# A change to a kernel

A Trainium2 kernel in Tile. Each change is traced through the code before it is run; then its result is given, and at the end why.

## The inputs

The reference program's inputs, by name, type and shape:

~~~text
x: float32 [16, 128, 32, 32]
L0_conv_gn_weight: float32 [128]
L0_conv_gn_bias: float32 [128]
L0_conv_w_qkv: float32 [384, 128]
L0_conv_w_out: float32 [128, 128]
L0_conv_b_out: float32 [128]
L0_ffn_sigma: float32 [16]
L0_ffn_phi: float32 [4096, 16]
L0_ffn_M_u: float32 [4, 3, 128, 128]
L0_ffn_M_phi_plus: float32 [4, 16, 128, 128]
L0_ffn_M_phi_minus: float32 [4, 16, 128, 128]
L0_ffn_log_weights: float32 [4]
L0_ffn_gumbel: float32 [4]
L1_conv_w1: float32 [128, 128, 3, 3]
L1_conv_w2: float32 [128, 128, 3, 3]
L1_conv_gamma1: float32 [128]
L1_conv_beta1: float32 [128]
L1_conv_mean1: float32 [128]
L1_conv_var1: float32 [128]
L1_conv_gamma2: float32 [128]
L1_conv_beta2: float32 [128]
L1_conv_mean2: float32 [128]
L1_conv_var2: float32 [128]
L1_ffn_gate_w: float32 [64, 128]
L1_ffn_gate_b: float32 [64]
L1_ffn_weight1: float32 [64, 129, 512]
L1_ffn_weight2: float32 [64, 513, 128]
~~~

## The kernel

This version passes the check below. Parts that the changes do not touch are left out, as marked.

~~~python
from contextlib import ExitStack
import concourse.bass as bass
import concourse.tile as tile
from concourse import mybir
from concourse.masks import make_identity
from concourse._compat import with_exitstack
F32 = mybir.dt.float32
AF = mybir.ActivationFunctionType
ALU = mybir.AluOpType
AX = mybir.AxisListType
PSUM = bass.MemoryType.PSUM
P = 128
B, C, H, W = 16, 128, 32, 32
N = H * W
NT = N // 128
HALF = 512
HEADS, DH = 4, 32
# ... lines 18 to 31 stand in the diff
MB = 8
E, HID = 64, 512
NHC = HID // P
TOPK = 8
NPAIR = B // 2
EG = 4
CG = 2 * B
HP = H + 2
(V_GNW, V_GNB, V_BOUT, V_G1, V_B1, V_M1, V_V1, V_G2, V_B2, V_M2, V_V2) = range(11)
@with_exitstack
def metaformer_kernel(ctx: ExitStack, tc: tile.TileContext, io: dict, out: bass.AP):
    nc = tc.nc
    xs = io["x"].rearrange("b c h w -> b c (h w)")
    outs = out.rearrange("b c h w -> b c (h w)")
    const = ctx.enter_context(tc.tile_pool(name="const", bufs=1))
    ident = const.tile([P, P], F32, name="ident")
# ... lines 48 to 58 left out
    xt = {}
# ... lines 60 to 82 left out
    def token_norm(dst, src, m, r):
        for j in range(NT):
            nc.vector.tensor_scalar(
                dst[:, j, :], src[:, j, :], m[:, j : j + 1], r[:, j : j + 1],
                ALU.subtract, ALU.mult,
            )
    def token_norm_act(work, dst, src, m, r):
        nm = work.tile([P, NT], F32, name="nm", tag="nm")
        nc.vector.scalar_tensor_tensor(nm, m, -1.0, r, ALU.mult, ALU.mult)
        for j in range(NT):
            nc.scalar.activation(
                dst[:, j, :], src[:, j, :], AF.Identity,
                bias=nm[:, j : j + 1], scale=r[:, j : j + 1],
            )
# ... lines 97 to 102 stand in the diff
    def interleave(sample, depth=2, every=5, beside=None):
        live, b, step = [], 0, 0
        while live or b < B:
            if b < B and len(live) < depth and step % every == 0:
                live.append(sample(b))
                b += 1
            step += 1
            for g in list(live):
                if next(g, live) is live:
                    live.remove(g)
            if beside is not None:
                next(beside, None)
# ... lines 115 to 128 stand in the diff
        soft = lconst.tile([P, NF], F32, name="soft")
        nc.vector.tensor_tensor(soft, lw[:, 0, :], lw[:, 1, :], ALU.add)
        st = lconst.tile([P, 8], F32, name="st")
        nc.vector.tensor_reduce(st[:, 0:1], soft, AX.X, ALU.max, negate=True)
        nc.scalar.activation(soft, soft, AF.Exp, bias=st[:, 0:1], accum_out=st[:, 1:2])
        nc.vector.reciprocal(st[:, 2:3], st[:, 1:2])
        nc.vector.tensor_scalar(soft, soft, st[:, 2:3], None, ALU.mult)
        nc.vector.tensor_reduce(st[:, 3:4], soft, AX.X, ALU.max)
        hard = lconst.tile([P, NF], F32, name="hard")
        nc.vector.tensor_scalar(hard, soft, st[:, 3:4], None, ALU.is_ge)
        nc.vector.memset(st[:, 4:5], 1.0)
        for i in range(NF):
            h = hard[:, i : i + 1]
            nc.vector.tensor_tensor(h, h, st[:, 4:5], ALU.mult)
            nc.vector.tensor_tensor(st[:, 4:5], st[:, 4:5], h, ALU.subtract)
# ... lines 144 to 150 stand in the diff
        sig = lconst.tile([P, 1], F32, name="sig")
        nc.sync.dma_start(sig, io["sigma"])
        nc.scalar.activation(sig, sig, AF.Sqrt)
        nc.scalar.activation(sig, sig, AF.Sqrt)
# ... lines 155 to 169 stand in the diff
            for b in range(2):
                load(b)
            wqk = aconst.tile([P, 2 * C], F32, name="wqk")
            nc.gpsimd.dma_start(wqk, io["w_qk"])
            wv = aconst.tile([P, C], F32, name="wv")
            nc.gpsimd.dma_start(wv, io["w_v"])
            wout = aconst.tile([P, C], F32, name="wout")
            nc.gpsimd.dma_start(wout, io["w_out"])
            mask = aconst.tile([P, P], F32, name="mask")
            nc.vector.memset(mask, 0.0)
            for h in range(HEADS):
                s = slice(h * DH, (h + 1) * DH)
                nc.vector.memset(mask[s, s], 1.0)
            mu = aconst.tile([P, NF, KU, C], F32, name="mu")
            nc.gpsimd.dma_start(mu, io["M_u"])
            nc.vector.tensor_scalar(mu[:, 0], mu[:, 0], wmix[:, 0:1], None, ALU.mult)
            for i in range(1, NF):
                nc.vector.scalar_tensor_tensor(
                    mu[:, i], mu[:, i], wmix[:, i : i + 1], mu[:, i - 1], ALU.mult, ALU.add
                )
            def big():
                return ps.tile([P, N], F32, name="big", tag="big", bufs=3)
            def attention(b):
                if b + 2 < B:
                    load(b + 2)
                xb = xt[b]
                pt = big().rearrange("p (j c) -> p j c", c=C)
                transpose_in(pt, xb)
                tok = work.tile([P, NT, C], F32, name="tok", tag="tok", bufs=3)
# ... lines 199 to 205 stand in the diff
                nc.vector.tensor_reduce(gt[:, NT:], gt[:, :NT], AX.X, ALU.add)
                yield
                pg = ps.tile([P, 1], F32, name="pg", tag="s")
                nc.tensor.matmul(pg, avg, gt[:, NT:], start=True, stop=True)
                ga = work.tile([P, 3], F32, name="ga", tag="ga")
                nc.vector.tensor_scalar(ga[:, 0:1], pg, 1.0 / NT, 1e-5, ALU.mult, ALU.add)
                rsqrt(ga[:, 1:2], ga[:, 0:1], ga[:, 2:3])
                nc.gpsimd.tensor_tensor(ga[:, 2:3], ga[:, 1:2], vec(V_GNW), ALU.mult)
                px = big()
                transpose_out(px, tok)
                xn = work.tile([P, N], F32, name="xn", tag="xn", bufs=3)
                nc.scalar.activation(xn, px, AF.Identity, bias=vec(V_GNB), scale=ga[:, 2:3])
                yield
                pk = big().rearrange("p (g d) -> p g d", d=DH)
                pkt = pk.rearrange("p (j h) d -> p j (h d)", h=HEADS)
                for j in range(NT):
# ... lines 222 to 225 left out
                ke = work.tile([P, NT * HEADS, DH], F32, name="ke", tag="ke")
                ket = ke.rearrange("p (j h) d -> p j (h d)", h=HEADS)
                ks = work.tile([P, 2, NT * HEADS], F32, name="ks", tag="ks")
                nc.vector.tensor_reduce(ks[:, 0, :], pk, AX.X, ALU.max)
                nc.vector.tensor_tensor(
                    ke, pk, ks[:, 0, :].unsqueeze(2).to_broadcast([P, NT * HEADS, DH]), ALU.subtract
# ... lines 232 to 248 left out
                pt = big().rearrange("p (j c) -> p j c", c=C)
# ... lines 250 to 262 left out
                yield
                pw = ps.tile([P, P], F32, name="pw", tag="s")
                nc.tensor.matmul(pw, cx, wout, start=True, stop=True)
                wy = work.tile([P, P], F32, name="wy", tag="wy")
                nc.vector.tensor_copy(wy, pw)
                yield
                pw = ps.tile([P, P], F32, name="pw", tag="s")
                nc.tensor.matmul(pw, wv, wy, start=True, stop=True)
                wt = work.tile([P, P], F32, name="wt", tag="wt")
                nc.vector.tensor_copy(wt, pw)
                yield
                py = big()
                for hf in range(2):
                    cs = slice(hf * HALF, (hf + 1) * HALF)
                    nc.tensor.matmul(py[:, cs], wt, xn[:, cs], start=True, stop=True)
# ... lines 278 to 286 stand in the diff
                token_norm_act(work, ub, ub, m, r)
                yield
# ... lines 289 to 295 stand in the diff
                    for tap in range(KU):
                        a = max(lo, tap)
                        nc.tensor.matmul(
                            pa[:, a:hi], mu[:, NF - 1 - si, tap, :], u[:, a - tap : hi - tap],
                            start=(tap == 0), stop=(tap == KU - 1),
                        )
                    if si == 2:
                        yield
                nc.vector.tensor_tensor(xb, pa, xb, ALU.add)
                nc.sync.dma_start(xd[b], xb)
            def filters():
                nc.sync.dma_start(wf, io["wf"])
                for m in range(EPR // MB):
                    es = slice(m * MB, (m + 1) * MB)
                    for i in range(NF):
                        mi = setup.tile([P, MB, C], F32, name="mi", tag="mi")
                        nc.sync.dma_start(mi, io["M_phi"][i, :, es, :])
                        yield
                        yield
                        if i == 0:
                            nc.vector.tensor_scalar(mst[:, es, :], mi, coef[:, 0:1], None, ALU.mult)
                        else:
# ... lines 318 to 489 stand in the diff
        es = slice(g * EG, (g + 1) * EG)
        w1t = pool.tile([P, EG, HID], F32, name="w1t", tag="w1t")
        nc.sync.dma_start(w1t, w1[es, 0:C, :].rearrange("e d h -> d e h"))
        w2t = pool.tile([P, EG, NHC, C], F32, name="w2t", tag="w2t")
        nc.sync.dma_start(
            w2t.rearrange("p e c o -> p e (c o)"),
            w2[es, 0:HID, :].rearrange("e (p c) o -> p e (c o)", c=NHC),
        )
        expert_weights[g] = w1t, w2t
    with ExitStack() as c1:
# ... lines 500 to 505 stand in the diff
            nc.sync.dma_start(cwn, io[f"w{n + 1}"])
            cw.append(cwn)
        gw = cconst.tile([P, E], F32, name="gw")
        nc.sync.dma_start(gw, io["gate_w"])
        gb = cconst.tile([P, 1], F32, name="gb")
        for j in range(2):
            nc.sync.dma_start(gb[j * E : (j + 1) * E, :], io["gate_b"])
            nc.sync.dma_start(b2[j * E : (j + 1) * E, :], w2[:, HID, :])
        nc.sync.dma_start(b1, w1[:, C, :])
        bn = cconst.tile([P, 2, 2], F32, name="bn")
        for n, (g_, b_, m_, v_) in enumerate(((V_G1, V_B1, V_M1, V_V1), (V_G2, V_B2, V_M2, V_V2))):
            sc, sh = bn[:, n, 0:1], bn[:, n, 1:2]
            nc.scalar.activation(sc, vec(v_), AF.Sqrt, bias=eps5)
            nc.vector.reciprocal(sc, sc)
            nc.vector.tensor_tensor(sc, sc, vec(g_), ALU.mult)
# ... lines 521 to 523 left out
        for n in range(2):
            for i in range(2):
                pt = cconst.tile([P, HP, HP], F32, name=f"pad{n}{i}", tag=f"pad{n}{i}")
                nc.gpsimd.memset(pt, 0.0)
                pad[n].append(pt)
        def rows(t, hf):
            return t[:, 1 + hf * 16 : 1 + hf * 16 + 16, 1 : 1 + W]
        def conv(src, wt, hf):
            pc = ps.tile([P, 16, W], F32, name="pcv", tag="cv", bufs=3)
            for tap in range(9):
                dy, dx = divmod(tap, 3)
                nc.tensor.matmul(
                    pc, wt[:, tap, :],
                    src[:, hf * 16 + dy : hf * 16 + dy + 16, dx : dx + W],
                    start=(tap == 0), stop=(tap == 8),
                )
            return pc
        def big():
# ... lines 542 to 553 stand in the diff
            nc.scalar.copy(tok, pt)
            m, q, r = token_stats(work, pt, 1e-6)
            yield
            token_norm(tok, tok, m, r)
            yield
            px = big()
            transpose_out(px, tok)
            nc.scalar.copy(p1[:, 1 : 1 + H, 1 : 1 + W], px.rearrange("p (h w) -> p h w", w=W))
            yield
            for hf in range(2):
                pc = conv(p1, cw[0], hf)
                nc.scalar.activation(
                    rows(p2, hf), pc, AF.Relu, bias=bn[:, 0, 1:2], scale=bn[:, 0, 0:1]
                )
                yield
# ... lines 569 to 578 left out
            pt = tokens(big())
# ... lines 580 to 587 left out
            pu = big()
# ... lines 589 to 592 left out
            if j == 0:
                lgs[pr] = work.tile([P, N], F32, name="lg", tag="lg")
            lg = lgs[pr]
            js = slice(j * E, (j + 1) * E)
            pl = big()
            for hf in range(2):
                cs = slice(hf * HALF, (hf + 1) * HALF)
# ... lines 600 to 603 left out
            yield
            top = work.tile([P, TOPK], F32, name="top", tag="top")
            nc.vector.max(top, lg)
            lr = work.tile([P, N], F32, name="lr", tag="lr", bufs=1)
            nc.vector.match_replace(lr, top, lg, -3.0e38)
            nc.vector.tensor_tensor(lr, lg, lr, ALU.not_equal)
            ss = work.tile([P, 3], F32, name="ss", tag="ss")
            nc.vector.tensor_scalar(ss[:, 0:1], top[:, 0:1], -1.0, None, ALU.mult)
# ... lines 612 to 620 stand in the diff
            gtt = work.tile([P, NT, P], F32, name="gtt", tag="lr", bufs=1)
            nc.scalar.copy(gtt, pg)
            yield
            pp = ps.tile([P, C], F32, name="pp", tag="s", bufs=1)
            for i in range(NT):
                for jj in range(2):
                    es = slice(jj * E, (jj + 1) * E)
                    nc.tensor.matmul(
                        pp[es, :], gtt[:, i, es], toks[b - 1 + jj][:, i, :],
                        start=(i == 0), stop=(i == NT - 1), skip_group_check=True,
                    )
            pl = work.tile([P, C], F32, name="pl", tag="pl")
            nc.vector.tensor_copy(pl, pp)
            yield
            pp = ps.tile([P, P], F32, name="ppt", tag="s", bufs=1)
            nc.tensor.transpose(pp, pl, ident)
# ... lines 637 to 643 stand in the diff
    ed = edram.tile([E, CG, C], F32, name="ed")
# ... lines 645 to 651 stand in the diff
            ph = ps.tile([P, HID], F32, name="ph", tag="ph")
            for i in range(EG):
                e = g * EG + i
                nc.tensor.matmul(
                    ph[i * CG : (i + 1) * CG, :],
                    pooled[:, e : e + 2, :].rearrange("p e b -> p (e b)"), w1t[:, i, :],
                    start=True, stop=False, skip_group_check=True,
                )
            for i in range(EG):
                e = g * EG + i
                nc.tensor.matmul(
                    ph[i * CG : (i + 1) * CG, :], ident[0:E, e : e + 1].to_broadcast([E, CG]), b1,
                    start=False, stop=True, skip_group_check=True,
                )
            hs = work.tile([P, HID], F32, name="hs", tag="hs")
            nc.scalar.activation(hs, ph, AF.Gelu)
            return hs
        def output(g, hs):
            w2t = expert_weights[g][1]
            hv = hs.rearrange("q (p c) -> q c p", c=NHC)
            pt = ps.tile([P, NHC, P], F32, name="pht", tag="pht")
            for c in range(NHC):
                nc.tensor.transpose(pt[:, c, :], hv[:, c, :], ident)
            ht = work.tile([P, NHC, P], F32, name="ht", tag="ht")
            nc.vector.tensor_copy(ht, pt)
            po = ps.tile([P, C], F32, name="peo", tag="peo")
            for c in range(NHC):
                for i in range(EG):
                    cg = slice(i * CG, (i + 1) * CG)
                    nc.tensor.matmul(
                        po[cg, :], ht[:, c, cg], w2t[:, i, c, :],
                        start=(c == 0), stop=(c == NHC - 1), skip_group_check=True,
                    )
            og = work.tile([P, C], F32, name="og", tag="og")
            nc.vector.tensor_copy(og, po)
# ... lines 687 to 701 stand in the diff
            nc.sync.dma_start(
                ob[j * E : (j + 1) * E],
                ed[:, :B, :].rearrange("e (q j) o -> j e q o", j=2)[j],
            )
        nc.vector.tensor_tensor(ob, ob, b2.unsqueeze(1).to_broadcast([P, NPAIR, C]), ALU.add)
    with ExitStack() as f1:
        ps = f1.enter_context(tc.tile_pool(name="fps", bufs=4, space=PSUM))
        for pr in range(NPAIR):
            py = [ps.tile([P, N], F32, name=f"pfy{j}", tag="pfy") for j in range(2)]
            for hf in range(2):
                cs = slice(hf * HALF, (hf + 1) * HALF)
                for j in range(2):
                    js = slice(j * E, (j + 1) * E)
                    nc.tensor.matmul(
                        py[j][:, cs], ob[js, pr, :], gates[pr][js, cs], start=True, stop=True
# ... lines 717 to 721 left out
def layout(inputs):
    import numpy as np
    f = {k: np.asarray(v) for k, v in inputs.items()}
    a = {
# ... lines 726 to 729 left out
        "sigma": np.tile(f["L0_ffn_sigma"], P // K).reshape(P, 1),
# ... lines 731 to 735 left out
        "w1": f["L1_conv_w1"].transpose(1, 2, 3, 0).reshape(C, 9, C),
        "w2": f["L1_conv_w2"].transpose(1, 2, 3, 0).reshape(C, 9, C),
        "gate_w": f["L1_ffn_gate_w"].T,
        "gate_b": f["L1_ffn_gate_b"].reshape(E, 1),
        "weight1": f["L1_ffn_weight1"],
        "weight2": f["L1_ffn_weight2"],
        "vecs": np.stack(
# ... lines 743 to 746 left out
                    "L1_conv_gamma1", "L1_conv_beta1", "L1_conv_mean1", "L1_conv_var1",
                    "L1_conv_gamma2", "L1_conv_beta2", "L1_conv_mean2", "L1_conv_var2",
                )
            ],
# ... lines 751 to 770 stand in the diff
    from concourse.bass_utils import run_bass_kernel_spmd as _run
    nc = _bacc.Bacc("TRN2", target_bir_lowering=False, num_devices=1)
    arrays, io = {}, {}
    for name, a in layout(inputs).items():
        arrays[f"in_{name}"] = a
        io[name] = nc.dram_tensor(
            f"in_{name}", a.shape, mybir.dt.from_np(a.dtype), kind="ExternalInput"
        ).ap()
    out = nc.dram_tensor("out_0", (B, C, H, W), F32, kind="ExternalOutput").ap()
    with tile.TileContext(nc) as tc:
        metaformer_kernel(tc, io, out)
    r = _run(nc, [arrays], core_ids=[0])
    return r.results[0]["out_0"]
~~~

## The check

Each version is built for the chip and then run in the instruction-level simulator with its race detector on. The run must end, and the outputs must be finite and agree with the reference within bounds. A version can fail by a data race, a semaphore race, a deadlock, NaN or inf, wrong values, a read of memory that it has not written, or a refusal by the build. The simulator fills memory that was never written with NaN and refuses most reads of bytes that still belong to an earlier tile. Tile gives a tile its slot at its first write; tiles of one tag take their slots in the order in which the code first writes them, while other ready work may be reordered; a deadlock over slots is found when the kernel is built.

## Change 1, to the kernel above

~~~diff
--- before.py
+++ after.py
@@ -18,14 +18,12 @@
 SCALE = DH ** -0.5
 K, KU, NF = 16, 3, 4
 SEGS = [(0, 128), (128, 256), (256, 512), (512, 1024)]
-L = 256
-NBLK = N // L
+NQ = 8
+NM = NQ // 2
 NCH = 16
 JL = 8
-CB = 2 * JL
-CW = 2 * CB
-NQ = 4
-QC = NCH // NQ
+CW = 2 * NM * 2 * JL
+ROT = 0.5 ** 0.5
 KR = 2 * K
 RG = P // KR
 EPR = P // RG
@@ -97,6 +95,9 @@
     def transpose_in(pt, src):
         for j in range(NT):
             nc.tensor.transpose(pt[:, j, :], src[:, j * P : (j + 1) * P], ident)
+    def transpose_in_classes(pt, src):
+        for q in range(NQ):
+            nc.tensor.transpose(pt[:, q, :], src.rearrange("c (s q) -> c q s", q=NQ)[:, q], ident)
     def transpose_out(pt, src):
         for j in range(NT):
             nc.tensor.transpose(pt[:, j * P : (j + 1) * P], src[:, j, :], ident)
@@ -115,14 +116,13 @@
         if beside is not None:
             for _ in beside:
                 pass
+    dram = ctx.enter_context(tc.tile_pool(name="dram", bufs=1, space=bass.MemoryType.DRAM))
+    seg = const.tile([P, NF], F32, name="seg")
     with ExitStack() as l0:
-        dram = l0.enter_context(tc.tile_pool(name="dram", bufs=1, space=bass.MemoryType.DRAM))
         lconst = l0.enter_context(tc.tile_pool(name="lconst", bufs=1))
-        u0 = l0.enter_context(ExitStack())
-        upool = u0.enter_context(tc.tile_pool(name="upool", bufs=1, side="right"))
         xd = [dram.tile([P, N], F32, name=f"xd{b}", tag=f"xd{b}") for b in range(B)]
-        vd = [dram.tile([P, CB, NBLK, 3, B], F32, name=f"vd{c}", tag=f"vd{c}") for c in range(NCH)]
-        yd = [dram.tile([P, P, C], F32, name=f"yd{jh}", tag=f"yd{jh}") for jh in range(2)]
+        vd = dram.tile([B, P, NCH, CW], F32, name="vd", tag="vd")
+        yd = dram.tile([2 * NM, P, 2, B, C], F32, name="yd", tag="yd")
         lw = lconst.tile([P, 2, NF], F32, name="lw")
         nc.sync.dma_start(lw[:, 0, :], bass.AP(io["log_weights"].tensor, 0, [[0, P], [1, NF]]))
         nc.sync.dma_start(lw[:, 1, :], bass.AP(io["gumbel"].tensor, 0, [[0, P], [1, NF]]))
@@ -144,7 +144,6 @@
         wmix = lconst.tile([P, NF], F32, name="wmix")
         nc.vector.tensor_tensor(wmix, hard, soft, ALU.subtract)
         nc.vector.tensor_tensor(wmix, wmix, soft, ALU.add)
-        seg = lconst.tile([P, NF], F32, name="seg")
         nc.vector.tensor_copy(seg[:, 0:1], hard[:, 0:1])
         for i in range(1, NF):
             nc.vector.tensor_tensor(seg[:, i : i + 1], seg[:, i - 1 : i], hard[:, i : i + 1], ALU.add)
@@ -155,15 +154,64 @@
         coef = lconst.tile([P, NF], F32, name="coef")
         nc.vector.tensor_scalar(coef, wmix, sig, None, ALU.mult)
         mst = lconst.tile([P, EPR, C], F32, name="mst")
-        ph = lconst.tile([P, NBLK, NCH, CW], F32, name="ph")
-        wf = upool.tile([P, 2, NCH, CW], F32, name="wf")
-        utok = {}
+        ph = lconst.tile([P, NCH, CW], F32, name="ph")
         with ExitStack() as a0:
             aconst = a0.enter_context(tc.tile_pool(name="aconst", bufs=1))
             xpool = a0.enter_context(tc.tile_pool(name="xpool", bufs=6))
             setup = a0.enter_context(tc.tile_pool(name="setup", bufs=2))
             work = a0.enter_context(tc.tile_pool(name="awork", bufs=2))
             ps = a0.enter_context(tc.tile_pool(name="aps", bufs=2, space=PSUM))
+            wf = aconst.tile([P, NQ, 2 * P], F32, name="wf")
+            wfm = aconst.tile([P, NQ // 2, 2 * P], F32, name="wfm")
+            def class_values(parity, values):
+                pe = big().rearrange("p (i w) -> p i w", i=NM)
+                for i, q in enumerate((0, 2, 4, 6)):
+                    values(q + parity, pe[:, i])
+                t = work.tile([P, 2, 2 * P], F32, name="et", tag="et")
+                nc.scalar.copy(t, pe[:, 2:])
+                ab = work.tile([P, 2, 2, 2, P], F32, name=f"ab{parity}", tag=f"ab{parity}")
+                a, b = (ab[:, i].rearrange("p q r j -> p q (r j)") for i in range(2))
+                nc.vector.tensor_tensor(a, pe[:, :2], t, ALU.add)
+                if parity:
+                    ts = work.tile([P, 2, 2 * P], F32, name="ets", tag="ets")
+                    nc.scalar.mul(ts, pe[:, 2:], ROT)
+                    nc.vector.scalar_tensor_tensor(
+                        b.rearrange("p q w -> p (q w)"),
+                        pe[:, :2].rearrange("p q w -> p (q w)"), ROT,
+                        ts.rearrange("p q w -> p (q w)"), ALU.mult, ALU.subtract,
+                    )
+                else:
+                    nc.vector.tensor_tensor(b, pe[:, :2], t, ALU.subtract)
+                return ab
+            def butterflies(eng, ab, out, parity):
+                def dst(m, r):
+                    return out[:, :, parity, m, r, :]
+                def pair(m):
+                    return out[:, :, parity, m].rearrange("p c r j -> p r c j")
+                def split(t):
+                    return t.rearrange("p (c j) -> p c j", j=JL)
+                def split2(t):
+                    return t.rearrange("p r (c j) -> p r c j", j=JL)
+                a0, a2, b0, b2 = ab[:, 0, 0], ab[:, 0, 1], ab[:, 1, 0], ab[:, 1, 1]
+                eng.tensor_tensor(pair(0), split2(a0), split2(a2), ALU.add)
+                if parity == 0:
+                    eng.tensor_tensor(pair(2), split2(a0), split2(a2), ALU.subtract)
+                    for m, r, op in ((1, 0, ALU.add), (1, 1, ALU.subtract),
+                                     (3, 0, ALU.subtract), (3, 1, ALU.add)):
+                        eng.tensor_tensor(dst(m, r), split(b0[:, r]), split(b2[:, 1 - r]), op)
+                    return
+                eng.tensor_tensor(dst(2, 0), split(a0[:, 1]), split(a2[:, 1]), ALU.subtract)
+                eng.tensor_tensor(dst(2, 1), split(a2[:, 0]), split(a0[:, 0]), ALU.subtract)
+                sd = work.tile([P, 2, 2, P], F32, name="sd", tag="sd")
+                eng.tensor_tensor(sd[:, 0], ab[:, 1, :, 0], ab[:, 1, :, 1], ALU.add)
+                eng.tensor_tensor(sd[:, 1], ab[:, 1, :, 1], ab[:, 1, :, 0], ALU.subtract)
+                (s1, s3), (d1, d3) = ((split(sd[:, i, q]) for q in range(2)) for i in range(2))
+                eng.tensor_tensor(dst(1, 0), s1, d3, ALU.add)
+                eng.tensor_tensor(dst(1, 1), d1, s3, ALU.subtract)
+                eng.tensor_tensor(dst(3, 0), d1, s3, ALU.add)
+                eng.tensor_tensor(dst(3, 1), d3, s1, ALU.subtract)
+            def spectrum_tile():
+                return work.tile([P, NCH, 2, NM, 2, JL], F32, name="xf", tag="xf")
             def load(b):
                 xt[b] = xpool.tile([P, N], F32, name=f"x{b}", tag="x")
                 nc.sync.dma_start(xt[b], xs[b])
@@ -199,7 +247,7 @@
                 nc.scalar.copy(tok, pt)
                 m, q, r = token_stats(work, pt, 1e-6)
                 yield
-                token_norm(tok, tok, m, r)
+                token_norm_act(work, tok, tok, m, r)
                 gt = work.tile([P, NT + 1], F32, name="gt", tag="gt")
                 nc.vector.scalar_tensor_tensor(gt[:, :NT], q, 1.0 / C, r, ALU.mult, ALU.mult)
                 nc.vector.tensor_tensor(gt[:, :NT], gt[:, :NT], r, ALU.mult)
@@ -278,9 +326,8 @@
                 nc.vector.scalar_tensor_tensor(xb, py, vec(V_BOUT), xb, ALU.add, ALU.add)
                 yield
                 pt = big().rearrange("p (j c) -> p j c", c=C)
-                transpose_in(pt, xb)
-                ub = upool.tile([P, NT, C], F32, name=f"ut{b}", tag=f"ut{b}")
-                utok[b] = ub
+                transpose_in_classes(pt, xb)
+                ub = work.tile([P, NT, C], F32, name="ub", tag="ub")
                 nc.scalar.copy(ub, pt)
                 m, q, r = token_stats(work, pt, 1e-5)
                 yield
@@ -289,7 +336,24 @@
                 pu = big()
                 transpose_out(pu, ub)
                 u = work.tile([P, N], F32, name="u", tag="u")
-                nc.scalar.copy(u, pu)
+                nc.scalar.copy(
+                    u.rearrange("p (s q) -> p q s", q=NQ), pu.rearrange("p (q s) -> p q s", q=NQ)
+                )
+                yield
+                xf = spectrum_tile()
+                for parity in range(2):
+                    ab = class_values(
+                        parity,
+                        lambda q, dst: nc.tensor.matmul(
+                            dst, ub[:, q, :], wf[:, q, :], start=True, stop=True
+                        ),
+                    )
+                    butterflies(nc.vector if parity else nc.gpsimd, ab, xf, parity)
+                    yield
+                nc.sync.dma_start(
+                    vd[b].rearrange("p c w -> p (c w)"),
+                    xf.rearrange("p c x m r j -> p (c x m r j)"),
+                )
                 yield
                 pa = big()
                 for si, (lo, hi) in enumerate(SEGS):
@@ -318,172 +382,109 @@
                             nc.vector.scalar_tensor_tensor(
                                 mst[:, es, :], mi, coef[:, i : i + 1], mst[:, es, :], ALU.mult, ALU.add
                             )
-                wfm = setup.tile([P, 2, NCH, CW], F32, name="wfm", tag="wfm", bufs=1)
-                nc.sync.dma_start(wfm, io["wfm"])
-                for p in range(NBLK):
-                    phi = setup.tile([P, 2, 2, P], F32, name="phi", tag="phi")
-                    nc.sync.dma_start(phi, io["phi"][:, p])
+                nc.vector.tensor_scalar(wfm, wf[:, 1::2, :], -1.0, None, ALU.mult)
+                phi = setup.tile([P, NQ, 2, P], F32, name="phi", tag="phi", bufs=1)
+                nc.sync.dma_start(phi, io["phi"])
+                yield
+                def values(q, dst):
+                    for sgn in range(2):
+                        w = wfm[:, q // 2, :] if sgn and q % 2 else wf[:, q, :]
+                        nc.tensor.matmul(
+                            dst, phi[:, q, sgn, :], w, start=(sgn == 0), stop=(sgn == 1)
+                        )
+                xf = spectrum_tile()
+                for parity in range(2):
+                    butterflies(nc.vector, class_values(parity, values), xf, parity)
                     yield
-                    yield
-                    pp = ps.tile([P, NCH, CW], F32, name="pph", tag="s")
-                    for h in range(2):
-                        for sgn, w in enumerate((wf, wfm)):
-                            nc.tensor.matmul(
-                                pp, phi[:, h, sgn, :], w[:, h], start=(h == 0 and sgn == 0),
-                                stop=(h == 1 and sgn == 1),
-                            )
-                    nc.scalar.copy(ph[:, p], pp)
+                half = CW // 2
+                e, o = (xf[:, :, i].rearrange("p c m r j -> p c (m r j)") for i in range(2))
+                nc.vector.tensor_tensor(ph[:, :, :half], e, o, ALU.add)
+                nc.vector.tensor_tensor(ph[:, :, half:], e, o, ALU.subtract)
             interleave(attention, 4, 4, filters())
-        wi = l0.enter_context(tc.tile_pool(name="wipool", bufs=1)).tile(
-            [P, 3, 2, 2, L], F32, name="wi"
-        )
-        nc.sync.dma_start(wi[:, 0], io["wi"])
-        for v, s in ((2, 3), (1, 2)):
-            nc.vector.tensor_scalar(wi[:, v], wi[:, 0], seg[:, NF - 1 - s : NF - s], None, ALU.mult)
-        nc.vector.tensor_scalar(
-            wi[:, 0, :, :, P:], wi[:, 0, :, :, P:], seg[:, NF - 2 : NF - 1], None, ALU.mult
-        )
-        with ExitStack() as f0:
-            vpool = f0.enter_context(tc.tile_pool(name="vpool", bufs=2))
-            psu = f0.enter_context(tc.tile_pool(name="psu", bufs=3, space=PSUM))
-            raw = []
-            for i in range(2):
-                r = vpool.tile([P, NBLK, QC, 2, CB], F32, name=f"raw{i}", tag=f"raw{i}", bufs=1)
-                nc.gpsimd.memset(r, 0.0)
-                raw.append(r)
-            for q in range(NQ):
-                v = vpool.tile([P, QC, CB, NBLK, 3, B], F32, name="v", tag="v")
-                for b in range(B):
-                    pu = psu.tile([P, NBLK, QC, 2, CB], F32, name="pu", tag="pu")
-                    for n in range(NBLK):
-                        for h in range(2):
-                            nc.tensor.matmul(
-                                pu[:, n].rearrange("p c r j -> p (c r j)"),
-                                utok[b][:, 2 * n + h, :],
-                                wf[:, h, q * QC : (q + 1) * QC, :].rearrange("p c w -> p (c w)"),
-                                start=(h == 0), stop=(h == 1),
-                            )
-                    r = raw[b % 2]
-                    nc.scalar.copy(r[:, 1:], pu[:, : NBLK - 1])
-                    vb = v.rearrange("p c j n k b -> p n c j k b")[:, :, :, :, :, b]
-                    nc.vector.tensor_tensor(
-                        vb[:, :, :, :, 1], pu[:, :, :, 0, :], r[:, :, :, 1, :], ALU.subtract
-                    )
-                    nc.vector.tensor_tensor(
-                        vb[:, :, :, :, 2], pu[:, :, :, 1, :], r[:, :, :, 0, :], ALU.add
-                    )
-                    nc.scalar.mul(vb[:, :, :, :, 0], vb[:, :, :, :, 2], -1.0)
-                for cl in range(QC):
-                    nc.sync.dma_start(vd[q * QC + cl], v[:, cl])
-        u0.close()
         with ExitStack() as g0:
             gpl = g0.enter_context(tc.tile_pool(name="gpl", bufs=2))
             cpl = g0.enter_context(tc.tile_pool(name="cpl", bufs=2))
-            psg = g0.enter_context(tc.tile_pool(name="psg", bufs=1, space=PSUM))
-            psy = g0.enter_context(tc.tile_pool(name="psy", bufs=4, space=PSUM))
+            psg = g0.enter_context(tc.tile_pool(name="psg", bufs=3, space=PSUM))
+            psy = g0.enter_context(tc.tile_pool(name="psy", bufs=2, space=PSUM))
             gs, vs = {}, {}
-            NB = EPR // 4
+            NB = EPR // 2
             def begin(c):
-                gs[c] = gpl.tile([P, NBLK, 2, CB, C], F32, name="g", tag="g")
-                vs[c] = cpl.tile([P, CB, NBLK, 3, B], F32, name="vc", tag="vc")
-                nc.sync.dma_start(vs[c], vd[c])
+                gs[c] = gpl.tile([P, CW, C], F32, name="g", tag="g")
+                xc = cpl.tile([P, B, 2, NM, 2, JL], F32, name="xc", tag="xc", bufs=1)
+                nc.sync.dma_start(
+                    xc.rearrange("p b x m r j -> p b (x m r j)"),
+                    vd.rearrange("b p c w -> p b c w")[:, :, c, :],
+                )
+                v = cpl.tile([P, 2 * NM * JL, 3, B], F32, name="v", tag="v")
+                vs[c] = v
+                vv = v.rearrange("p (x m j) k b -> p x k b m j", x=2, m=NM)
+                for r in range(2):
+                    for x, op in enumerate((ALU.add, ALU.subtract)):
+                        nc.gpsimd.tensor_tensor(
+                            vv[:, x, 1 + r], xc[:, :, 0, :, r, :], xc[:, :, 1, :, r, :], op
+                        )
+                nc.gpsimd.tensor_scalar(v[:, :, 0, :], v[:, :, 2, :], -1.0, None, ALU.mult)
             def generate(c, q):
-                pg = [psg.tile([P, 2, 4, NBLK, CW], F32, name=f"pg{i}", tag=f"pg{i}") for i in range(2)]
-                for i in range(4):
+                pg = psg.tile([P, RG, 2, CW], F32, name="pg", tag="pg")
+                for i in range(2):
                     for r in range(RG):
                         rs = slice(r * KR, (r + 1) * KR)
                         nc.tensor.matmul(
-                            pg[r // 2][:, r % 2, i], mst[rs, 4 * q + i, :], ph[rs, :, c, :],
-                            start=True, stop=True,
+                            pg[:, r, i], mst[rs, 2 * q + i, :], ph[rs, c, :], start=True, stop=True,
                         )
-                gv = gs[c].rearrange("p n r j (g q i) -> p q (n r j) g i", g=RG, q=NB)[:, q]
-                for i in range(2):
-                    src = pg[i].rearrange("p g i n w -> p (n w) g i")
-                    dst = gv[:, :, 2 * i : 2 * i + 2, :]
-                    if i == 0:
-                        nc.scalar.copy(dst, src)
-                    else:
-                        nc.vector.tensor_copy(dst, src)
-            def multiply(c, k, py, fresh):
+                dst = gs[c].rearrange("p w (g q i) -> p q w g i", g=RG, q=NB)[:, q]
+                src = pg.rearrange("p g i w -> p w g i")
+                if q % 2:
+                    nc.vector.tensor_copy(dst, src)
+                else:
+                    nc.scalar.copy(dst, src)
+            def multiply(c, m, x, py, fresh):
                 g, v = gs[c], vs[c]
-                queues = [[] for _ in range(NBLK)]
-                for jh in range(2):
-                    for n in range(NBLK):
-                        grp = NBLK - 1 - n if jh else n
-                        jj = jh * JL + k
-                        out = py[grp * 2 * B : (grp + 1) * 2 * B, k % 2, jh, :]
-                        for p in range(n + 1):
-                            for ri in range(2):
-                                queues[grp].append((
-                                    out,
-                                    v[:, jj, n - p, 1 - ri : 3 - ri, :].rearrange("p k b -> p (k b)"),
-                                    g[:, p, ri, jj, :],
-                                    p == 0 and ri == 0, p == n and ri == 1,
-                                ))
-                for step in range(len(queues[0])):
-                    for grp in range(NBLK):
-                        out, lhs, rhs, first, last = queues[grp][step]
-                        st = grp not in fresh
-                        fresh.add(grp)
-                        nc.tensor.matmul(
-                            out, lhs, rhs, start=st, stop=last, skip_group_check=True,
-                        )
+                for kl in range(JL // RG):
+                    for ri in range(2):
+                        for grp in range(RG):
+                            jl = RG * kl + grp
+                            rows = slice(grp * 2 * B, (grp + 1) * 2 * B)
+                            nc.tensor.matmul(
+                                py[rows, x, kl, :],
+                                v[:, (x * NM + m) * JL + jl, 1 - ri : 3 - ri, :]
+                                .rearrange("p k b -> p (k b)"),
+                                g[:, ((x * NM + m) * 2 + ri) * JL + jl, :],
+                                start=(grp not in fresh), stop=(ri == 1), skip_group_check=True,
+                            )
+                            fresh.add(grp)
             begin(0)
             for q in range(NB):
                 generate(0, q)
             for c in range(NCH):
                 if c + 1 < NCH:
                     begin(c + 1)
-                ys = cpl.tile([P, 2, JL, C], F32, name="ys", tag="ys")
-                for k in range(JL):
-                    if c + 1 < NCH:
-                        generate(c + 1, k)
-                    if k % 2 == 0:
-                        py = psy.tile([P, 2, 2, C], F32, name="py", tag="py")
-                        fresh = set()
-                    multiply(c, k, py, fresh)
-                    if k % 2 == 1:
-                        dst = ys[:, :, k - 1 : k + 1, :].rearrange("p h k e -> p k h e")
-                        if k % 4 == 1:
-                            nc.scalar.copy(dst, py)
-                        else:
-                            nc.vector.tensor_copy(dst, py)
-                for jh in range(2):
+                ys = cpl.tile([P, 2, NM, JL // RG, C], F32, name="ys", tag="ys")
+                for m in range(NM):
+                    py = psy.tile([P, 2, JL // RG, C], F32, name="py", tag="py")
+                    fresh = set()
+                    for x in range(2):
+                        if c + 1 < NCH:
+                            for q in range(2):
+                                generate(c + 1, 4 * m + 2 * x + q)
+                        multiply(c, m, x, py, fresh)
+                    t = cpl.tile([P, JL // RG, C], F32, name="yt", tag="yt")
+                    nc.scalar.copy(t, py[:, 1])
+                    nc.vector.tensor_tensor(ys[:, 0, m], py[:, 0], t, ALU.add)
+                    nc.vector.tensor_tensor(ys[:, 1, m], py[:, 0], t, ALU.subtract)
+                for kl in range(JL // RG):
+                    j0 = c * JL + kl * RG
                     nc.sync.dma_start(
-                        yd[jh][c * JL : (c + 1) * JL].rearrange("j p e -> p j e"), ys[:, jh]
+                        yd[:, j0 : j0 + RG].rearrange("x g r b e -> (g r b) x e"),
+                        ys.rearrange("p x m k e -> p k (x m) e")[:, kl],
                     )
-        xpool = ctx.enter_context(tc.tile_pool(name="xpool2", bufs=1, side="right"))
-        with ExitStack() as i0:
-            ypl = i0.enter_context(tc.tile_pool(name="ypl", bufs=3))
-            psi = i0.enter_context(tc.tile_pool(name="psi", bufs=3, space=PSUM))
-            for b in range(B):
-                xt[b] = xpool.tile([P, N], F32, name=f"x{b}", tag=f"x{b}")
-                nc.sync.dma_start(xt[b], xd[b])
-            for b in range(B):
-                yt = ypl.tile([P, 2, NBLK, 2, C], F32, name="yt", tag="yt")
-                for jh in range(2):
-                    nc.sync.dma_start(
-                        yt[:, jh],
-                        yd[jh].rearrange("j (n r b) e -> j b n r e", n=NBLK, r=2)[:, b],
-                    )
-                px = psi.tile([P, N], F32, name="px", tag="px")
-                for n in range(NBLK):
-                    for jh in range(2):
-                        for ri in range(2):
-                            nc.tensor.matmul(
-                                px[:, n * L : (n + 1) * L],
-                                yt[:, jh, NBLK - 1 - n if jh else n, ri, :],
-                                wi[:, min(n, 2), jh, ri, :],
-                                start=(jh == 0 and ri == 0), stop=(jh == 1 and ri == 1),
-                            )
-                nc.vector.tensor_tensor(xt[b], px, xt[b], ALU.add)
+    xpool = ctx.enter_context(tc.tile_pool(name="xpool2", bufs=1, side="right"))
     gpool = ctx.enter_context(tc.tile_pool(name="gpool", bufs=1))
-    gates = []
+    gd = [dram.tile([P, N], F32, name=f"gd{pr}", tag=f"gd{pr}") for pr in range(NPAIR)]
     pooled = gpool.tile([P, E + 1, B], F32, name="pooled")
     nc.vector.memset(pooled[:, E, :], 0.0)
     b1 = gpool.tile([E, HID], F32, name="b1")
     b2 = gpool.tile([P, C], F32, name="b2")
-    wexp = ctx.enter_context(tc.tile_pool(name="wexp", bufs=1))
     w1, w2 = io["weight1"], io["weight2"]
     expert_weights = {}
     def load_experts(pool, g):
@@ -500,6 +501,11 @@
         cconst = c1.enter_context(tc.tile_pool(name="cconst", bufs=1))
         work = c1.enter_context(tc.tile_pool(name="cwork", bufs=2))
         ps = c1.enter_context(tc.tile_pool(name="cps", bufs=2, space=PSUM))
+        wi = cconst.tile([P, NQ, 2, P], F32, name="wi")
+        nc.sync.dma_start(wi, io["wi"])
+        for si, (lo, hi) in enumerate(SEGS[1:], 1):
+            w = wi[:, :, :, lo // NQ : hi // NQ]
+            nc.vector.tensor_scalar(w, w, seg[:, NF - 1 - si : NF - si], None, ALU.mult)
         cw = []
         for n in range(2):
             cwn = cconst.tile([P, 9, C], F32, name=f"cw{n}", tag=f"cw{n}")
@@ -542,12 +548,73 @@
             return ps.tile([P, N], F32, name="big", tag="big", bufs=2)
         def tokens(t):
             return t.rearrange("p (j c) -> p j c", c=C)
+        yts = {}
+        def load(b):
+            xt[b] = xpool.tile([P, N], F32, name=f"x{b}", tag=f"x{b}")
+            nc.sync.dma_start(xt[b], xd[b])
+            yts[b] = work.tile([P, 2, NM, 2, C], F32, name="y", tag="y")
+            for r in range(2):
+                nc.sync.dma_start(
+                    yts[b].rearrange("p x m r e -> p r (x m) e")[:, r],
+                    yd.rearrange("x j r b e -> b r j x e")[b, r],
+                )
+        def classes(z, y):
+            def flat(t):
+                return t.rearrange("p r e -> p (r e)")
+            g = nc.gpsimd
+            a = y[:, 0].rearrange("p m r e -> p m (r e)")
+            zf = z.rearrange("p q r e -> p q (r e)")
+            g.tensor_tensor(zf[:, 1:4:2], a[:, :2], a[:, 2:], ALU.add)
+            g.tensor_tensor(zf[:, 5:8:2], a[:, :2], a[:, 2:], ALU.subtract)
+            g.tensor_tensor(zf[:, 0], zf[:, 1], zf[:, 3], ALU.add)
+            g.tensor_tensor(zf[:, 4], zf[:, 1], zf[:, 3], ALU.subtract)
+            for q, r, op in ((2, 0, ALU.subtract), (2, 1, ALU.add),
+                             (6, 0, ALU.add), (6, 1, ALU.subtract)):
+                g.tensor_tensor(z[:, q, r], z[:, 5, r], z[:, 7, 1 - r], op)
+            v = nc.vector
+            b = y[:, 1]
+            t = work.tile([P, 2, 2, C], F32, name="zc", tag="zc", bufs=1)
+            for i, r, op in ((0, 0, ALU.subtract), (0, 1, ALU.add),
+                             (1, 0, ALU.add), (1, 1, ALU.subtract)):
+                v.tensor_tensor(t[:, i, r], b[:, 0, r], b[:, 2, 1 - r], op)
+            sd = work.tile([P, 2, 2, C], F32, name="zs", tag="zs", bufs=1)
+            v.tensor_tensor(sd[:, 0], b[:, 1::2, 0], b[:, 1::2, 1], ALU.add)
+            v.tensor_tensor(sd[:, 1], b[:, 1::2, 0], b[:, 1::2, 1], ALU.subtract)
+            d = work.tile([P, 2, 2, C], F32, name="zd", tag="zd", bufs=1)
+            v.tensor_tensor(d[:, 0, 0], sd[:, 1, 0], sd[:, 0, 1], ALU.subtract)
+            v.tensor_tensor(d[:, 0, 1], sd[:, 0, 0], sd[:, 1, 1], ALU.add)
+            v.tensor_tensor(d[:, 1, 0], sd[:, 1, 0], sd[:, 0, 1], ALU.add)
+            v.tensor_tensor(d[:, 1, 1], sd[:, 0, 0], sd[:, 1, 1], ALU.subtract)
+            for q, sc in ((1, ROT), (5, -ROT)):
+                v.scalar_tensor_tensor(
+                    zf[:, q], flat(d[:, 0]), sc, flat(t[:, 0]), ALU.mult, ALU.add
+                )
+            for q, r, sc in ((3, 0, -ROT), (3, 1, ROT), (7, 0, ROT), (7, 1, -ROT)):
+                v.scalar_tensor_tensor(
+                    z[:, q, r], d[:, 1, 1 - r], sc, t[:, 1, r], ALU.mult, ALU.add
+                )
+        load(0)
         toks = {}
         lgs = {}
         def convolve_and_route(b):
-            xb = xt[b]
             pr, j = divmod(b, 2)
             p1, p2 = pad[0][b % 2], pad[1][b % 2]
+            if b + 1 < B:
+                load(b + 1)
+            xb = xt[b]
+            z = work.tile([P, NQ, 2, C], F32, name="z", tag="z", bufs=1)
+            classes(z, yts.pop(b))
+            yield
+            px = big()
+            for q in range(NQ):
+                for r in range(2):
+                    nc.tensor.matmul(
+                        px[:, q * P : (q + 1) * P], z[:, q, r, :], wi[:, q, r, :],
+                        start=(r == 0), stop=(r == 1),
+                    )
+            xv = xb.rearrange("p (s q) -> p q s", q=NQ)
+            nc.vector.tensor_tensor(xv, px.rearrange("p (q s) -> p q s", q=NQ), xv, ALU.add)
+            yield
             pt = tokens(big())
             transpose_in(pt, xb)
             tok = work.tile([P, NT, C], F32, name="tok", tag="tok")
@@ -612,9 +679,9 @@
             nc.scalar.activation(lg, lg, AF.Exp, bias=ss[:, 0:1], accum_out=ss[:, 1:2])
             yield
             nc.vector.reciprocal(ss[:, 2:3], ss[:, 1:2])
-            gt = gpool.tile([P, N], F32, name=f"gt{pr}", tag=f"gt{pr}")
-            gates.append(gt)
+            gt = work.tile([P, N], F32, name="gt", tag="gt")
             nc.vector.scalar_tensor_tensor(gt, lg, ss[:, 2:3], lr, ALU.mult, ALU.mult)
+            nc.sync.dma_start(gd[pr], gt)
             yield
             pg = tokens(big())
             transpose_in(pg, gt)
@@ -637,7 +704,6 @@
             nc.vector.tensor_copy(
                 pooled[:, :E, 2 * pr : 2 * pr + 2], pp.rearrange("p (j e) -> p e j", j=2)
             )
-        load_experts(wexp, 0)
         interleave(convolve_and_route, 4, 4)
     epool = ctx.enter_context(tc.tile_pool(name="epool", bufs=1))
     edram = ctx.enter_context(tc.tile_pool(name="edram", bufs=1, space=bass.MemoryType.DRAM))
@@ -645,7 +711,7 @@
     ob = epool.tile([P, NPAIR, C], F32, name="ob")
     with ExitStack() as e1:
         work = e1.enter_context(tc.tile_pool(name="ework", bufs=2))
-        wexp2 = e1.enter_context(tc.tile_pool(name="wexp2", bufs=4))
+        wexp2 = e1.enter_context(tc.tile_pool(name="wexp2", bufs=5))
         ps = e1.enter_context(tc.tile_pool(name="eps", bufs=2, space=PSUM))
         def hidden(g):
             w1t = expert_weights[g][0]
@@ -687,15 +753,20 @@
             nc.gpsimd.dma_start(
                 ed[g * EG : (g + 1) * EG].rearrange("e b o -> (e b) o"), og
             )
-        for g in range(1, 5):
+        for g in range(5):
             load_experts(wexp2, g)
+        gates = []
+        for pr in range(NPAIR):
+            gt = epool.tile([P, N], F32, name=f"gt{pr}", tag=f"gt{pr}")
+            nc.sync.dma_start(gt, gd[pr])
+            gates.append(gt)
         last = None
         for g in range(E // EG):
             hs = hidden(g)
             if last is not None:
                 output(g - 1, last)
                 if g + 4 < E // EG:
-                    load_experts(wexp if (g + 4) % 5 == 0 else wexp2, g + 4)
+                    load_experts(wexp2, g + 4)
             last = hs
         output(E // EG - 1, last)
         for j in range(2):
@@ -751,20 +822,16 @@
             axis=1,
         ),
     }
-    taps = f["L0_ffn_phi"][:N].reshape(NBLK, 2, P, K).transpose(2, 0, 1, 3)
-    phi = np.zeros((P, NBLK, 2, 2, RG, 2, K), np.float32)
-    for s in range(2):
-        phi[:, :, :, s, :, s, :] = taps[:, :, :, None, :]
-    a["phi"] = phi.reshape(P, NBLK, 2, 2, P)
-    j = np.arange(L).reshape(2, NCH, JL).transpose(1, 0, 2).reshape(NCH, CB)
-    t = np.arange(L).reshape(2, P).T
-    ang = 2 * np.pi * ((t[:, :, None, None] * (4 * j + 1)) % (4 * L)) / (4 * L)
-    wf = np.stack([np.cos(ang), -np.sin(ang)], 3).reshape(P, 2, NCH, CW)
-    a["wf"] = wf.astype(np.float32)
-    a["wfm"] = (wf * np.where(np.arange(P) % 2, -1, 1)[:, None, None, None]).astype(np.float32)
-    j, t = np.arange(L).reshape(2, P).T, np.arange(L)
-    ang = 2 * np.pi * (((4 * j[:, :, None] + 1) * t) % (4 * L)) / (4 * L)
-    a["wi"] = (np.stack([np.cos(ang), -np.sin(ang)], 2) / L).astype(np.float32)
+    taps = f["L0_ffn_phi"][:N].reshape(P, NQ, K)
+    phi = np.zeros((P, NQ, 2, RG, 2, K), np.float32)
+    for i in range(2):
+        phi[:, :, i, :, i, :] = taps[:, :, None, :]
+    a["phi"] = phi.reshape(P, NQ, 2, P)
+    j, t = np.arange(P), np.arange(N).reshape(P, NQ)
+    ang = 2 * np.pi * ((t[:, :, None] * (4 * j + 1)) % (4 * N)) / (4 * N)
+    a["wf"] = np.concatenate([np.cos(ang), -np.sin(ang)], 2).astype(np.float32)
+    ang = ang.transpose(2, 1, 0)
+    a["wi"] = (np.stack([np.cos(ang), -np.sin(ang)], 2) / N).astype(np.float32)
     return {k: np.ascontiguousarray(v) for k, v in a.items()}
 def kernel(**inputs):
     import concourse.bacc as _bacc
~~~

### Trace

1. Hunks in order.
 - Constants: NQ=8, NM=4, CW=2·4·2·8=128, ROT added.
 - `transpose_in_classes` is added. `dram` and `seg` move to outer scope. `vd` is [16,128,16,128] and `yd` is [8,128,2,16,128].
 - `ph` is [P,16,128]. `wf`/`wfm`, `class_values`, `butterflies` and `spectrum_tile` (tags xf, ab0, ab1, et, ets, sd) are added.
 - Attention: `tok` is normalised on ScalarE, `ub` comes from `work`, and the spectrum goes to `vd`.
 - Filters: `ph` is built by the same butterflies. The old wi/f0 blocks go.
 - g0: `pg` is [P,RG,2,CW] with bufs=3, `py` has bufs=2, `ys` and `yd` are reshaped. i0 goes.
 - Second stage: `wi` scaling, `load`, `classes`, inverse matmuls, gates spilled to `gd`.
 - Experts: `wexp2` has 5 slots and gates are reloaded. Host tables are rebuilt.

2. Transform algebra. With t=8s+q and frequency j+128m, the angle gains 2πqm/8, so U_m = E_m + O_m and U_{m+4} = E_m − O_m, with w=e^{-iπ/4}. The host table `[cos, -sin]` gives X_q with r=0 real and r=1 imaginary. `class_values` places q=0,2,4,6 (+parity) in `pe[:, i]`, so a0=X0+X4, a2=X2+X6 and b likewise by difference. Even m=1 is b0 − i·b2: real b0r+b2i, imaginary b0i−b2r. The tuple `(1, 0, ALU.add), (1, 1, ALU.subtract)` with `b2[:, 1 - r]` says the same, and m=3 has opposite signs. Even parity closes.

3. Odd parity. m=0 is a0+a2. m=2 is −i·a0+i·a2, real a0i−a2i, imaginary a2r−a0r; both lines match. For m=1, (1−i)b0+(−1−i)b2 has real part s1+d3 and imaginary part d1−s3, where s=r+i and d=i−r. For m=3: d1+s3 and d3−s1. The four writes agree with this if s1, s3 come from `sd[:, 0]` and d1, d3 from `sd[:, 1]`.

4. Are they bound so? `(s1, s3), (d1, d3) = ((split(sd[:, i, q]) for q in range(2)) for i in range(2))`. The outer generator yields inner generators, not values. Python unpacks the outer level first: it draws the generator for i=0, then the one for i=1, and asks once more to see the end. Only then are the inner ones unpacked. An inner body reads `i` from the outer generator's cell, which holds 1 by then; only `range(2)` was evaluated early. So s1=sd[:,1,0]=d1 and s3=sd[:,1,1]=d3. `sd[:, 0]` is written and never read.

5. Consequence. dst(1,0) becomes d1+d3 instead of s1+d3; dst(1,1) becomes d1−d3 instead of d1−s3; dst(3,0) becomes d1+d3; dst(3,1) becomes d3−d1. So O_1 and O_3 are wrong, which spoils U_1, U_3, U_5, U_7: half of the frequencies. Attention and filters both call `butterflies` with parity 1, so both factors in g0 are wrong. The inverse uses all m. Segment 0 of `wi` is never scaled by `seg`, so at least 128 tokens carry the error whatever the selection. Everything is written and finite. By contrast `a, b = (ab[:, i]... for i in range(2))` is a single level and binds correctly.

6. PSUM in attention. `big` is 3×2 banks and `s` 2: eight. In `values` the group for one q closes (`sgn == 1`) before the next opens in its bank, so first_mm cannot spoil an open sum.

7. Slots. Samples start at least 4 steps apart. `xf` lives 3 steps and `ub` 5, so two slots serve the samples, with filters adding one short `xf`. `ab`, `et` and `sd` are consumed within one step. `wf` is loaded on the first turn of `filters`, before the first attention spectrum in code order. No cycle shows here; the lines that use `pk` are partly left out.

8. g0 space. `g` 2×65536, `xc` 8192, `v` 2×12288, `ys` 2×8192, `yt` 2×1024: 182272 bytes. `lconst` has mst 16384, ph 8192 and about 224 of small tiles: 24800. The sum 207072 is under about 212,800 by about 5,700 bytes; `const` is partly left out, with the visible `ident` at 512. PSUM: `pg` is 4 KiB, two banks ×3, plus `py` 2: eight.

9. `generate` banks. `mst[rs, ...]` with rs of 32 partitions gives four row tiles. `pg[:, r, i]` steps 2·128·4=1024 bytes per r, so r=0 and r=1 share one bank, and r=2 and r=3 the next. Before, a step of r was 4·4·32·4=2048 bytes, one bank per r. The Trainium skill's PSUM page says different row tiles must not access one bank at the same time, and such writes raise a collision. These matmuls are adjacent on TensorE and nothing separates them but the queue. This is a real hardware hazard. Whether the simulator's detector reports two same-queue writes this way is not settled by the printed lines.

10. `multiply`. k=1−ri:3−ri picks (real, imag) for ri=0 and (−imag, real) for ri=1; the product is right. `fresh` sets start once per quadrant in the one-bank `py`; later columns find clear bits and overwrite. The `yd` write merges (g r b) with strides 4096, 2048, 128, row = grp·32+r·16+b; the read back uses `[b, r]` as [j, x, e]. Both agree.

11. `classes`. ys[:,0]=Y_m+Y_{m+4} feeds even q: z2 = (A0−A2)+i(A1−A3), matching `(2, 0, ALU.subtract), (2, 1, ALU.add)`. GpSimd uses z[1,3,5,7] as scratch before VectorE overwrites; Tile orders these. GpSimd touches only SBUF. PSUM in that phase: 2·2+3+1=8.

12. Experts. Loads 0–4 fill five slots; load g+4 follows `output(g-1)`, so a slot is free. `gd` is in the outer `dram` pool, written before read.

13. Weighing. Step 4 is certain on every schedule, since it is fixed when the program is traced: half of the spectrum is computed from the wrong sums, giving finite wrong outputs. Step 9 could be reported earlier as a bank conflict, if the detector models row tiles on one queue. No refusal or stall was found. The forecast is wrong values, with a bank conflict as the alternative.

Verdict before the run: it gives wrong values (chance of passing: 5 in 100).

### Result

The version failed with a data race.

~~~text
PsumBankConflict: PSUM bank conflict (core 0): PE WRITE(pg_4118) and the earlier PE WRITE(pg_4118) both use PSUM bank 0, partitions 0-31, and nothing orders them: the earlier instruction is PE instruction #1345 and engine PE is only synchronized with PE instructions through #1344. PSUM collision: two Tensor Engine matmuls from different row tiles (stationary operands at SBUF partitions 0 and 32, tiling mode 32x128) write the same PSUM bank quadrant (partitions 0-127 and 0-127) without ordering. The PE array runs different row tiles of one tiling mode concurrently; on trn2 this is NRT error 1004 (PSUM_COLLISION) at 4 or more fp32 columns per matmul and silently wrong sums at 1-2 columns.
Prior Instruction I-4119 :  PE Matmult wait:S[DVE_49]>=1048 out=[dt.float32@pg_4118_set:[[1024, 128], [1, 128]]] in=[dt.float32@ph_131_set:[[2048, 32], [1, 128]], dt.float32@mst_130_set:[[4096, 32], [1, 128]]] start_tensor_calc=True stop_tensor_calc=True tile_size=(32, 128) tile_position=(0, 0) 
Current Instruction I-4120 :  PE Matmult out=[dt.float32@pg_4118_set+256:[[1024, 128], [1, 128]]] in=[dt.float32@ph_131_set+65536:[[2048, 32], [1, 128]], dt.float32@mst_130_set+131072:[[4096, 32], [1, 128]]] start_tensor_calc=True stop_tensor_calc=True tile_size=(32, 128) tile_position=(32, 0) 
~~~

## Trying a fix

Step 9: I-4119 and I-4120 are row tiles 0 and 32, and `pg_4118_set+256` lies 1024 bytes on, in the same bank. Each `r` needs 2048 bytes; four `i` per call supply them within eight banks. Step 4's late-bound `i` is mended too.

~~~diff
--- before.py
+++ after.py
@@ -206,5 +206,5 @@
                 eng.tensor_tensor(sd[:, 0], ab[:, 1, :, 0], ab[:, 1, :, 1], ALU.add)
                 eng.tensor_tensor(sd[:, 1], ab[:, 1, :, 1], ab[:, 1, :, 0], ALU.subtract)
-                (s1, s3), (d1, d3) = ((split(sd[:, i, q]) for q in range(2)) for i in range(2))
+                (s1, s3), (d1, d3) = ([split(sd[:, i, q]) for q in range(2)] for i in range(2))
                 eng.tensor_tensor(dst(1, 0), s1, d3, ALU.add)
                 eng.tensor_tensor(dst(1, 1), d1, s3, ALU.subtract)
@@ -405,8 +405,8 @@
             gpl = g0.enter_context(tc.tile_pool(name="gpl", bufs=2))
             cpl = g0.enter_context(tc.tile_pool(name="cpl", bufs=2))
-            psg = g0.enter_context(tc.tile_pool(name="psg", bufs=3, space=PSUM))
+            psg = g0.enter_context(tc.tile_pool(name="psg", bufs=1, space=PSUM))
             psy = g0.enter_context(tc.tile_pool(name="psy", bufs=2, space=PSUM))
             gs, vs = {}, {}
-            NB = EPR // 2
+            NB = EPR // 4
             def begin(c):
                 gs[c] = gpl.tile([P, CW, C], F32, name="g", tag="g")
@@ -426,17 +426,20 @@
                 nc.gpsimd.tensor_scalar(v[:, :, 0, :], v[:, :, 2, :], -1.0, None, ALU.mult)
             def generate(c, q):
-                pg = psg.tile([P, RG, 2, CW], F32, name="pg", tag="pg")
-                for i in range(2):
+                pg = [psg.tile([P, 2, 4, CW], F32, name=f"pg{i}", tag=f"pg{i}") for i in range(2)]
+                for i in range(4):
                     for r in range(RG):
                         rs = slice(r * KR, (r + 1) * KR)
                         nc.tensor.matmul(
-                            pg[:, r, i], mst[rs, 2 * q + i, :], ph[rs, c, :], start=True, stop=True,
+                            pg[r // 2][:, r % 2, i], mst[rs, 4 * q + i, :], ph[rs, c, :],
+                            start=True, stop=True,
                         )
-                dst = gs[c].rearrange("p w (g q i) -> p q w g i", g=RG, q=NB)[:, q]
-                src = pg.rearrange("p g i w -> p w g i")
-                if q % 2:
-                    nc.vector.tensor_copy(dst, src)
-                else:
-                    nc.scalar.copy(dst, src)
+                gv = gs[c].rearrange("p w (g q i) -> p q w g i", g=RG, q=NB)[:, q]
+                for i in range(2):
+                    src = pg[i].rearrange("p g i w -> p w g i")
+                    dst = gv[:, :, 2 * i : 2 * i + 2, :]
+                    if i == 0:
+                        nc.scalar.copy(dst, src)
+                    else:
+                        nc.vector.tensor_copy(dst, src)
             def multiply(c, m, x, py, fresh):
                 g, v = gs[c], vs[c]
@@ -466,6 +469,5 @@
                     for x in range(2):
                         if c + 1 < NCH:
-                            for q in range(2):
-                                generate(c + 1, 4 * m + 2 * x + q)
+                            generate(c + 1, 2 * m + x)
                         multiply(c, m, x, py, fresh)
                     t = cpl.tile([P, JL // RG, C], F32, name="yt", tag="yt")
~~~

Each `r` now owns one 2048-byte bank, so adjacent row tiles never meet. PSUM in g0 is 4 banks for `pg0` and `pg1` plus 2 for `py`; SBUF is unchanged. The eight calls `2 * m + x` cover all 32 entries of `mst`. The inner lists bind `i` at once, giving the sums of step 3. The remaining risk is a second fault after g0, in the stages the first run never reached; recounting the inverse butterflies found none. Chance of passing: 83 in 100.

The patched version passed the check.

The run confirms that the patched version is free of the conflict and agrees with the reference; it was not run on a chip. The patch cures the fault. It gives up the three rotating `pg` buffers: with `bufs=1`, a call's writes wait for the previous call's copies. Two PSUM banks stay unused in g0. The edit of the `(s1, s3), (d1, d3)` line was not run alone, so its share is unproven.

## Why change 1 failed

The rule, from the Trainium skill's PSUM page and the message alike, is that different row tiles of one tiling mode may not write one bank quadrant without ordering, and issue order on TensorE does not supply it. Before the change the shape `[P, 2, 4, NBLK, CW]` stepped 4·4·32·4 = 2048 bytes per row tile, a bank each. A chip would be harmed: with 128 columns per matmul, both sources give the collision error, 1004.

The trace in hindsight. Step 9 found the exact fault and its arithmetic. Its close leaves open whether the detector reports two same-queue writes; the mistake is in step 13, which lets that doubt put the bank conflict behind wrong values. The check runs with a race detector on and fails a version for a data race, the PSUM page says this pair raises a collision, and Tile gives two TensorE writes to one bank queue order only, which is not enough across row tiles. Adjacent matmuls in a fixed loop are also as certain as the binding error in step 4.

Step 13 does note that the conflict could be reported earlier, but gives that no weight: the race detector acts while the matmuls of `generate` run, whereas wrong values appear only when outputs are compared after the end.

The second fault, from step 4, stands up by reading: both inner generators read `i` after it has reached 1. The patched version lacks it, since its inner lists are built while `i` still has the value meant. Its effect alone was not run. The recounted sums in steps 8 and 10 hold.

To carry over. When a PSUM tile that row-tiled matmuls write is reshaped, recompute the byte step between row tiles. Where two row tiles of one tiling mode write the same quadrants, require a separate 2 KiB bank for each, or a wait or an explicit drain so that the first write completes before the second. Rank a conflict met while the kernel runs ahead of values compared at the end.
